# A change to a kernel

A Trainium2 kernel in Tile for eight cores. Each change is traced through the code before it is run; then its result is given, and at the end why.

## The inputs

From the reference program:

~~~python
kernel_name = 'mk_prb_d1_jaxref_r8_a74348'
~~~

The reference program's inputs, by name, type and shape, before any split over the cores:

~~~text
L0_attn_x: bfloat16 [8, 512, 128]
L0_attn_Wqkv: bfloat16 [384, 128]
L0_attn_bqkv: bfloat16 [384]
L0_attn_Wo: bfloat16 [128, 128]
L0_attn_bo: bfloat16 [128]
L0_ffn_Wqkv: bfloat16 [6, 128, 3072]
L0_ffn_q_scale: bfloat16 [6, 64]
L0_ffn_k_scale: bfloat16 [6, 64]
L0_ffn_Wo: bfloat16 [6, 1024, 128]
L0_ffn_ln_g: bfloat16 [6, 128]
L0_ffn_ln_b: bfloat16 [6, 128]
L0_ffn_W1: bfloat16 [6, 128, 682]
L0_ffn_b1: bfloat16 [6, 682]
L0_ffn_W2: bfloat16 [6, 341, 128]
L0_ffn_b2: bfloat16 [6, 128]
~~~

## The kernel

This version passes the check below.

~~~python
import math
import numpy as np
import concourse.bass as bass
import concourse.tile as tile
from concourse import mybir
BF = mybir.dt.bfloat16
F32 = mybir.dt.float32
A = mybir.AluOpType
AF = mybir.ActivationFunctionType
NPBF = mybir.dt.np(BF)
DEPTH, NH, DH, S, D, NI = 6, 16, 64, 512, 128, 341
MB = [(0, 128), (128, 128), (256, 85)]
HT = 256
def input_shard_spec():
    return {"L0_attn_x": (("core_a", "core_b", "hbm"), None, None)}
def _tables():
    half = np.arange(0, DH, 2, dtype=np.float64)
    inv_freq = 1.0 / 10000.0 ** (half / DH)
    t = np.arange(S, dtype=np.float64)
    fr = t[:, None] * inv_freq[None, :]
    base = (half + 0.4 * DH) / (1.4 * DH)
    sc = base[None, :] ** ((t[:, None] - S // 2) / 16.0)
    cos, sin = np.cos(fr).T, np.sin(fr).T
    sc = sc.T
    tab = np.stack([cos * sc, sin * sc, cos / sc, sin / sc], 0)
    tab = np.concatenate([tab, tab, tab, tab], 1)
    return tab.astype(NPBF)
def _masks():
    p = np.arange(128) % 64
    i = np.arange(32)
    ok = (p[:, None] >= i[None, :]) & (p[:, None] <= i[None, :] + 32)
    m = np.where(ok, 0.0, -1e30).astype(np.float32)
    full = np.broadcast_to(m[:, None, None, None, :], (128, 2, 4, 2, 32)).copy()
    first = full.copy()
    first[0:32, 0, :, 0, :] = -1e30
    return np.stack([full, first], 0).reshape(2, 128, 512).astype(NPBF)
def kernel(tc, ins, outs):
    nc = tc.nc
    out = outs[0]
    PS = bass.MemoryType.PSUM
    tabD = nc.inline_tensor(_tables(), name="rot_tables")
    maskD = nc.inline_tensor(_masks(), name="band_masks")
    identD = nc.inline_tensor(np.eye(128).astype(NPBF), name="ident_bf")
    identFD = nc.inline_tensor(np.eye(128).astype(np.float32), name="ident_f32")
    cenD = nc.inline_tensor((np.eye(128) - 1.0 / 128).astype(NPBF), name="center")
    e4 = np.zeros((128, 32), np.float32)
    for p in range(128):
        e4[p, p // 32::4] = 1.0
    e4D = nc.inline_tensor(e4.astype(NPBF), name="onehot_pair")
    bc = np.zeros((128, 4, 128), np.float32)
    for hg in range(4):
        for p in range(128):
            bc[32 * hg + p // 32, hg, p] = 1.0
    bcD = nc.inline_tensor(bc.astype(NPBF), name="onehot_bcast")
    oh = np.zeros((128, 4, 32), np.float32)
    for pr in range(4):
        oh[0:64, pr, pr::8] = 1.0
        oh[64:128, pr, 4 + pr::8] = 1.0
    ohD = nc.inline_tensor(oh.astype(NPBF), name="onehot_head")
    import contextlib
    st = contextlib.ExitStack()
    with st:
        cst = st.enter_context(tc.tile_pool(name="cst", bufs=1))
        wp = st.enter_context(tc.tile_pool(name="wp", bufs=2))
        kp = st.enter_context(tc.tile_pool(name="kp", bufs=2))
        sb = st.enter_context(tc.tile_pool(name="sb", bufs=2))
        sm = st.enter_context(tc.tile_pool(name="sm", bufs=2))
        gen = st.enter_context(tc.tile_pool(name="gen", bufs=3, space=PS))
        pss = st.enter_context(tc.tile_pool(name="pss", bufs=4, space=PS))
        pnd = st.enter_context(tc.tile_pool(name="pnd", bufs=1, space=PS))
        def act(*a, **k):
            return nc.scalar.activation(*a, **k)
        def after(later, earlier):
            tc.add_manual_dep(later.ins, earlier.ins.name,
                              mybir.DependencyInfo(mybir.DependencyClass.NoSync, mybir.DependencyReason.DATA), reason="order")
        drp = st.enter_context(tc.tile_pool(name="drp", bufs=4, space=bass.MemoryType.DRAM))
        nc.scalar.preload_act_table_set("natural_log_exp_and_others")
        x_tok = cst.tile([128, 4, 128], BF, name="x_tok")
        nc.sync.dma_start(x_tok[:], ins["L0_attn_x"][0].rearrange("(c p) d -> p c d", p=128))
        ident = cst.tile([128, 128], BF, name="ident")
        nc.sync.dma_start(ident[:], identD[:, :])
        identF = cst.tile([128, 128], F32, name="identF")
        nc.sync.dma_start(identF[:], identFD[:, :])
        wqkv, wo, w1, w2 = [], [], [], []
        Wq, Wod, W1d, W2d = ins["L0_ffn_Wqkv"], ins["L0_ffn_Wo"], ins["L0_ffn_W1"], ins["L0_ffn_W2"]
        def load_layer(l):
            t = wp.tile([128, 3072], BF, name="wqkv_", tag="wqkv")
            for half in range(2):
                nc.sync.dma_start(t[:, 1024 * half:1024 * half + 1024].rearrange("p (h j) -> p h j", j=32),
                                  Wq[l][:, 0:2048].rearrange("p (h x j) -> p x h j", x=2, j=32)[:, half])
            nc.sync.dma_start(t[:, 2048:3072], Wq[l][:, 2048:3072])
            wqkv.append(t)
            t = wp.tile([128, 8, 128], BF, name="wo_", tag="wo")
            nc.sync.dma_start(t[:], Wod[l].rearrange("(p r) d -> r p d", r=128))
            wo.append(t)
            t = wp.tile([128, 682], BF, name="w1_", tag="w1")
            nc.sync.dma_start(t[:], W1d[l])
            w1.append(t)
            t = wp.tile([128, 3, 128], BF, name="w2_", tag="w2")
            nc.sync.dma_start(t[:, 0:2, :], W2d[l][0:256].rearrange("(m r) d -> r m d", r=128))
            nc.sync.dma_start(t[0:85, 2, :], W2d[l][256:341])
            w2.append(t)
        load_layer(0)
        tabs = cst.tile([128, 4, S], BF, name="tabs")
        nc.sync.dma_start(tabs[:], tabD[:, :, :].rearrange("k p t -> p k t"))
        vp = cst.tile([6, 13, 128], BF, name="vp")
        nc.vector.memset(vp[:], 0.0)
        qs, ks = ins["L0_ffn_q_scale"], ins["L0_ffn_k_scale"]
        for i, src in ((0, qs), (2, ks)):
            for half in range(2):
                nc.scalar.dma_start(vp[:, i + half, :].rearrange("l (g j) -> l g j", j=32),
                                    src[:, 32 * half:32 * half + 32].unsqueeze(1).to_broadcast([6, 4, 32]))
        nc.scalar.dma_start(vp[:, 4, :], ins["L0_ffn_ln_g"][:, :])
        nc.scalar.dma_start(vp[:, 5, :], ins["L0_ffn_ln_b"][:, :])
        nc.scalar.dma_start(vp[:, 6, :], ins["L0_ffn_b2"][:, :])
        b1 = ins["L0_ffn_b1"]
        for m, (o, n) in enumerate(MB):
            nc.scalar.dma_start(vp[:, 7 + m, 0:n], b1[:, o:o + n])
            nc.scalar.dma_start(vp[:, 10 + m, 0:n], b1[:, NI + o:NI + o + n])
        masks = cst.tile([128, 2, 512], BF, name="masks")
        nc.sync.dma_start(masks[:], maskD[:, :, :].rearrange("k p t -> p k t"))
        e4t = cst.tile([128, 32], BF, name="e4t")
        nc.sync.dma_start(e4t[:], e4D[:, :])
        bct = cst.tile([128, 4, 128], BF, name="bct")
        nc.sync.dma_start(bct[:], bcD[:, :, :])
        oht = cst.tile([128, 4, 32], BF, name="oht")
        nc.sync.dma_start(oht[:], ohD[:, :, :])
        cen = cst.tile([128, 128], BF, name="cen")
        nc.sync.dma_start(cen[:], cenD[:, :])
        o128 = cst.tile([128, 128], BF, name="o128")
        nc.vector.memset(o128[:], 1.0 / 128)
        eps = cst.tile([128, 1], F32, name="eps")
        nc.vector.memset(eps[:], 1e-5)
        nb32 = cst.tile([128, 1], F32, name="nb32")
        nc.vector.memset(nb32[:], -32.0 * math.log(2.0))
        nb64 = cst.tile([128, 1], F32, name="nb64")
        nc.vector.memset(nb64[:], -64.0 * math.log(2.0))
        wm = cst.tile([128, 3, 128], BF, name="wm")
        nc.scalar.dma_start(wm[:], ins["L0_attn_Wqkv"][:, :].rearrange("(k p) d -> p k d", p=128))
        wom = cst.tile([128, 16, 32], BF, name="wom")
        nc.gpsimd.memset(wom[:], 0.0)
        nc.scalar.dma_start(wom[:, :, 0:8], ins["L0_attn_Wo"][:, :].rearrange("o (r e) -> o r e", e=8))
        bqk = cst.tile([128, 2, 16], BF, name="bqk")
        nc.gpsimd.memset(bqk[:], 0.0)
        bm = ins["L0_attn_bqkv"][:].rearrange("(r c) -> c r", c=24)
        for g in range(4):
            for i in range(2):
                with nc.allow_non_contiguous_dma(reason="small bias"):
                    nc.scalar.dma_start(bqk[32 * g:32 * g + 8, i, :], bm[8 * i:8 * i + 8, :])
        bv = cst.tile([128, 4, 8], BF, name="bv")
        bvs = ins["L0_attn_bqkv"][:].rearrange("(b g c) -> g b c", g=4, c=24)
        for g in range(4):
            nc.scalar.dma_start(bv[32 * g:32 * g + 32, :, :], bvs[g:g + 1, :, 16:24].to_broadcast([32, 4, 8]))
        bo = cst.tile([128, 1], BF, name="bo")
        nc.scalar.dma_start(bo[:], ins["L0_attn_bo"][:].unsqueeze(1))
        X = [cst.tile([128, S], F32, name=f"X{i}") for i in range(2)]
        xs = [cst.tile([128, S], BF, name=f"xs{i}") for i in range(2)]
        xnT = cst.tile([128, S], BF, name="xnT")
        for t in xs:
            nc.vector.memset(t[64:128, 0:1], 0.0)
        xf = sb.tile([128, 4, 128], F32, name="xf", tag="rd")
        nc.vector.tensor_copy(xf[:], x_tok[:])
        stt = sm.tile([128, 4, 6], F32, name="stt")
        mv = cst.tile([128, 4, 2], F32, name="mv")
        for c in range(4):
            nc.vector.bn_stats(stt[:, c, :], xf[:, c, :])
            nc.vector.bn_aggr(mv[:, c, :], stt[:, c, :])
        rs = cst.tile([128, 4], F32, name="rs")
        nc.scalar.activation(rs[:], mv[:, :, 1], AF.Ln, bias=eps[:])
        nc.scalar.activation(rs[:], rs[:], AF.Exp, scale=-0.5)
        xn = sb.tile([128, 4, 128], F32, name="xn", tag="rd")
        for c in range(4):
            nc.vector.tensor_scalar(xn[:, c, :], xf[:, c, :], mv[:, c, 0:1], rs[:, c:c + 1], A.subtract, A.mult)
            pt = gen.tile([128, 512], F32, name="pt", tag="gen")
            nc.tensor.transpose(pt[:, 0:128], xn[:, c, :], identF[:])
            nc.vector.tensor_copy(X[0][:, 128 * c:128 * c + 128], pt[:, 0:128])
        def shift_copy(Xt, xst, lo, hi):
            nc.vector.tensor_copy(xst[0:64, lo:hi], Xt[0:64, lo:hi])
            a = max(lo, 1)
            nc.vector.tensor_copy(xst[64:128, a:hi], Xt[64:128, a - 1:hi - 1])
        shift_copy(X[0], xs[0], 0, 256)
        shift_copy(X[0], xs[0], 256, 512)
        nc.vector.tensor_copy(xnT[:], X[0][:])
        pv_ = gen.tile([128, 13, 8], BF, name="pv_", tag="gen")
        for i in range(13):
            nc.tensor.transpose(pv_[:, i, 0:6], vp[:, i, :], ident[0:6, 0:6])
        vec = cst.tile([128, 13, 6], F32, name="vec")
        nc.vector.tensor_copy(vec[:], pv_[:, :, 0:6])
        lnb = cst.tile([128, 6], BF, name="lnb")
        nc.vector.tensor_copy(lnb[:], vec[:, 5, :])
        rt, w1g, b1p = [], [], []
        def prep_layer(l):
            if l > 0:
                load_layer(l)
            t = wp.tile([128, 8, S], BF, name="rt_", tag="rt")
            for k in range(2):
                for half in range(2):
                    nc.vector.tensor_scalar(t[:, 4 * k + half, :], tabs[:, 2 * k, :], vec[:, 2 * k + half, l:l + 1], None, A.mult)
                    nc.vector.tensor_scalar(t[:, 4 * k + 2 + half, :], tabs[:, 2 * k + 1, :], vec[:, 2 * k + half, l:l + 1],
                                            -1.0 if half else 1.0, A.mult, A.mult)
            rt.append(t)
            t = wp.tile([128, 682], BF, name="w1g_", tag="w1g")
            nc.vector.tensor_scalar(t[:], w1[l][:], vec[:, 4, l:l + 1], None, A.mult)
            w1g.append(t)
            pb = gen.tile([128, 6], F32, name="pb", tag="gen")
            for m, (o, n) in enumerate(MB):
                nc.tensor.matmul(pb[0:n, m:m + 1], lhsT=w1[l][:, o:o + n], rhs=lnb[:, l:l + 1], start=True, stop=True)
                nc.tensor.matmul(pb[0:n, 3 + m:4 + m], lhsT=w1[l][:, NI + o:NI + o + n], rhs=lnb[:, l:l + 1], start=True, stop=True)
            t = wp.tile([128, 6], F32, name="b1p_", tag="b1p")
            for m, (o, n) in enumerate(MB):
                nc.vector.tensor_tensor(t[0:n, m:6:3], pb[0:n, m:6:3], vec[0:n, 7 + m:13:3, l], A.add)
            b1p.append(t)
        K = [kp.tile([128, 2, 4, 32 + S], BF, name="K", tag="K") for i in range(2)]
        for t in K:
            nc.gpsimd.memset(t[:, :, :, 0:32], 0.0)
        vnat_prev = {}
        def half_stream(hf):
            lo = HT * hf
            for l in range(DEPTH):
                W = wqkv[l]
                xsl = xs[0]
                Kt = K[l % 2]
                raws = []
                n2 = gen.tile([128, 2, HT], F32, name="n2", tag="gen")
                for kind in range(2):
                    raw = sb.tile([128, 2, 4, HT], BF, name="raw", tag="raw", bufs=3)
                    for j in range(2):
                        for half in range(2):
                            ps = gen.tile([128, 2, HT], F32, name="psqk", tag="gen")
                            for i in range(2):
                                col = 1024 * half + 512 * kind + 128 * (2 * j + i)
                                nc.tensor.matmul(ps[:, i, :], lhsT=W[:, col:col + 128], rhs=xsl[:, lo:lo + HT], start=True, stop=True)
                            act(raw[:, half, 2 * j:2 * j + 2, :], ps[:], AF.Copy)
                        sq = sb.tile([128, 2, 2, HT], BF, name="sq", tag="sq", bufs=2)
                        nc.vector.tensor_tensor(sq[:], raw[:, :, 2 * j:2 * j + 2, :], raw[:, :, 2 * j:2 * j + 2, :], A.mult)
                        for half in range(2):
                            for i in range(2):
                                hg = 2 * j + i
                                nc.tensor.matmul(n2[32 * hg:32 * hg + 32, kind, :], lhsT=e4t[:], rhs=sq[:, half, i, :],
                                                 start=(half == 0), stop=(half == 1), tile_position=(0, 32 * hg), skip_group_check=True)
                    raws.append(raw)
                    yield
                n2s = sm.tile([128, 2, HT], F32, name="n2s")
                nc.vector.tensor_scalar(n2s[:], n2[:], 1e-24, None, A.max)
                act(n2s[:], n2s[:], AF.Ln)
                rc = sm.tile([128, 2, HT], BF, name="rc")
                act(rc[:], n2s[:], AF.Exp, scale=-0.5)
                rbs = []
                for kind in range(2):
                    rb = sb.tile([128, 4, HT], BF, name="rb", tag="rb", bufs=3)
                    for j in range(2):
                        pb_ = gen.tile([128, 2, HT], F32, name="pb_", tag="gen")
                        for i in range(2):
                            nc.tensor.matmul(pb_[:, i, :], lhsT=bct[:, 2 * j + i, :], rhs=rc[:, kind, :], start=True, stop=True)
                        act(rb[:, 2 * j:2 * j + 2, :], pb_[:], AF.Copy)
                    rbs.append(rb)
                def table(k):
                    return rt[l][:, k:k + 2, lo:lo + HT].unsqueeze(2).to_broadcast([128, 2, 4, HT])
                def norm(kind):
                    return rbs[kind][:].unsqueeze(1).to_broadcast([128, 2, 4, HT])
                Ks = Kt[:, :, :, 32 + lo:32 + lo + HT]
                m2 = sb.tile([128, 2, 4, HT], BF, name="m2", tag="m2", bufs=1)
                nc.vector.tensor_tensor(Ks, raws[1][:], table(4), A.mult)
                nc.vector.tensor_tensor(m2[:], raws[1][:], table(6), A.mult)
                for half in range(2):
                    nc.vector.tensor_tensor(Ks[:, half], Ks[:, half], m2[:, 1 - half], A.add)
                yield
                vns, vss = [], []
                for cc in range(HT // 128):
                    c = lo // 128 + cc
                    vn = sb.tile([128, 1024], BF, name="vn", tag="vn", bufs=4)
                    for j in range(2):
                        pv = gen.tile([128, 512], F32, name="psv", tag="gen")
                        nc.tensor.matmul(pv[:], lhsT=xsl[:, 128 * c:128 * c + 128],
                                         rhs=W[:, 2048 + 512 * j:2560 + 512 * j], start=True, stop=True)
                        act(vn[:, 512 * j:512 * j + 512], pv[:], AF.Copy)
                    vs = sb.tile([128, 1024], BF, name="vs", tag="vs", bufs=3)
                    nc.sync.dma_start(vs[32:128, :], vn[0:96, :])
                    if c == 0:
                        nc.gpsimd.memset(vs[0:32, :], 0.0)
                    else:
                        nc.sync.dma_start(vs[0:32, :], vnat_prev[(l, c - 1)][96:128, :])
                    vnat_prev[(l, c)] = vn
                    vns.append(vn)
                    vss.append(vs)
                nc.vector.tensor_tensor(raws[0][:], raws[0][:], norm(0), A.mult)
                qa = sb.tile([128, 2, 4, HT], BF, name="qa", tag="qa", bufs=2)
                qb = sb.tile([128, 2, 4, HT], BF, name="qb", tag="qb", bufs=2)
                nc.vector.tensor_tensor(Ks, Ks, norm(1), A.mult)
                nc.vector.tensor_tensor(qa[:], raws[0][:], table(0), A.mult)
                nc.vector.tensor_tensor(qb[:], raws[0][:], table(2), A.mult)
                yield
                att = sb.tile([128, 8, HT], BF, name="att", tag="att", bufs=2)
                pT = sb.tile([128, 4, 2, 4, 2, 32], BF, name="pT", tag="pT", bufs=2)
                sss = []
                for g in range(4):
                    ss = pss.tile([128, 2, 4, 2, 32], F32, name="ss", tag="ss")
                    nc.tensor.matmul(ss[:].rearrange("p c a b t -> p (c a b t)"), lhsT=ident[:],
                                     rhs=masks[:, 1 if lo == 0 else 0, :], start=True, stop=False, skip_group_check=True)
                    sss.append(ss)
                for cc in range(2):
                    for hg in range(4):
                        for par in range(2):
                            for half, qt, qh in ((0, qa, 0), (1, qa, 1), (0, qb, 1), (1, qb, 0)):
                                for rg in range(2):
                                    for g in range(4):
                                        k0 = lo + 128 * cc + 32 * par + 64 * rg
                                        q0 = 128 * cc + 64 * rg + 32 * par
                                        nc.tensor.matmul(sss[g][64 * rg:64 * rg + 64, cc, hg, par, :],
                                                         lhsT=Kt[32 * g:32 * g + 32, half, hg, k0:k0 + 64],
                                                         rhs=qt[32 * g:32 * g + 32, qh, hg, q0:q0 + 32],
                                                         start=False, stop=(qt is qb and half == 1), tile_position=(32 * g, 64 * rg), skip_group_check=True)
                dn = gen.tile([128, 2, 64], F32, name="dn", tag="gen")
                for g in range(4):
                    act(pT[:, g], sss[g][:], AF.Exp, scale=8.0)
                for hg in range(4):
                    for g in range(4):
                        cg = 64 * (g % 2) + 32 * (g // 2)
                        nc.tensor.matmul(dn[cg:cg + 32], lhsT=oht[:, hg, :], rhs=pT[:, g, :, hg].rearrange("p c b t -> p c (b t)"),
                                         start=(hg == 0), stop=(hg == 3), tile_position=(0, cg), skip_group_check=True)
                dl = sm.tile([128, 2, 64], F32, name="dl")
                act(dl[:], dn[:], AF.Ln, scale=2.0 ** -32)
                dx = sm.tile([128, 2, 64], BF, name="dx")
                act(dx[:], dl[:], AF.Exp, scale=-1.0, bias=nb32[:])
                dd = drp.tile([128, 128], BF, name="dd")
                nc.sync.dma_start(dd[:, :], dx[:].rearrange("p c t -> p (c t)"))
                rd = sb.tile([128, 2, 2, 4, 2, 64], BF, name="rd", tag="rd", bufs=2)
                for hh in range(2):
                    src = dd[64 * hh:64 * hh + 64, :].rearrange("(o q x) t -> o q (x t)", o=1, q=2)[:, :, 0:1024]
                    nc.sync.dma_start(rd[64 * hh:64 * hh + 64].rearrange("p q r a c t -> p q (r a c t)"), src.to_broadcast([64, 2, 1024]))
                yield
                for cc in range(HT // 128):
                    pos = [pss.tile([128, 8, 64], F32, name="po", tag="ss") for _ in range(2)]
                    for pair in range(8):
                        for par in range(2):
                            vt = vns[cc] if par else vss[cc]
                            for rg in range(2):
                                for hh in range(2):
                                    nc.tensor.matmul(pos[rg][64 * hh:64 * hh + 64, pair, 32 * par:32 * par + 32],
                                                     lhsT=vt[64 * rg:64 * rg + 64, 128 * pair + 64 * hh:128 * pair + 64 * hh + 64],
                                                     rhs=pT[64 * rg:64 * rg + 64, 2 * (pair % 2) + hh, cc, pair // 2, par, :],
                                                     start=True, stop=True, tile_position=(64 * rg, 64 * hh), skip_group_check=True)
                    for rg in range(2):
                        nc.vector.tensor_tensor(att[:, :, 128 * cc + 64 * rg:128 * cc + 64 * rg + 64].rearrange("p (a q) t -> p q a t", q=2),
                                                pos[rg][:].rearrange("p (a q) t -> p q a t", q=2), rd[:, :, rg, :, cc], A.mult)
                yield
                pw = gen.tile([128, HT], F32, name="pw", tag="gen")
                for pair in range(8):
                    nc.tensor.matmul(pw[:], lhsT=wo[l][:, pair, :], rhs=att[:, pair, :], start=(pair == 0), stop=(pair == 7))
                Xa, Xb = X[0], X[1]
                nc.vector.tensor_tensor(Xb[:, lo:lo + HT], pw[:], Xa[:, lo:lo + HT], A.add)
                xf_ = xs[1]
                shift_copy(Xb, xf_, lo, lo + HT)
                pl = gen.tile([128, 2, HT], F32, name="pl", tag="gen")
                nc.tensor.matmul(pl[:, 0, :], lhsT=cen[:], rhs=xf_[:, lo:lo + HT], start=True, stop=True)
                sq2 = sm.tile([128, HT], BF, name="sq2")
                act(sq2[:], pl[:, 0, :], AF.Square)
                nc.tensor.matmul(pl[:, 1, :], lhsT=o128[:], rhs=sq2[:], start=True, stop=True)
                lv = sm.tile([128, HT], F32, name="lv")
                act(lv[:], pl[:, 1, :], AF.Ln, bias=eps[:])
                rv = sm.tile([128, HT], F32, name="rv")
                act(rv[:], lv[:], AF.Exp, scale=-0.5)
                xh = sm.tile([128, HT], BF, name="xh")
                nc.vector.tensor_tensor(xh[:], pl[:, 0, :], rv[:], A.mult)
                yield
                hT = sb.tile([128, 3, HT], BF, name="hT", tag="hT", bufs=2)
                for m, (o, n) in enumerate(MB):
                    ph = gen.tile([128, 2, HT], F32, name="ph", tag="gen")
                    nc.tensor.matmul(ph[0:n, 1, :], lhsT=w1g[l][:, NI + o:NI + o + n], rhs=xh[:], start=True, stop=True)
                    nc.tensor.matmul(ph[0:n, 0, :], lhsT=w1g[l][:, o:o + n], rhs=xh[:], start=True, stop=True)
                    gl = sm.tile([128, HT], BF, name="gl", bufs=3)
                    gi_ = act(gl[0:n, :], ph[0:n, 1, :], AF.Gelu, bias=b1p[l][0:n, 3 + m:4 + m])
                    nc.vector.scalar_tensor_tensor(hT[0:n, m, :], ph[0:n, 0, :], b1p[l][0:n, m:m + 1], gl[0:n, :], A.add, A.mult)
                pre = nc.scalar.preload_act_table_set("natural_log_exp_and_others")
                after(pre, gi_)
                p2 = gen.tile([128, HT], F32, name="p2", tag="gen")
                for m, (o, n) in enumerate(MB):
                    nc.tensor.matmul(p2[:], lhsT=w2[l][0:n, m, :], rhs=hT[0:n, m, :], start=(m == 0), stop=(m == 2))
                nc.vector.scalar_tensor_tensor(Xa[:, lo:lo + HT], p2[:], vec[:, 6, l:l + 1], Xb[:, lo:lo + HT], A.add, A.add)
                if l < DEPTH - 1:
                    shift_copy(Xa, xs[0], lo, lo + HT)
                yield
        attnT = cst.tile([128, S], F32, name="attnT")
        def main_attn():
            wT = cst.tile([128, 16, 24], BF, name="wT")
            for k in range(3):
                pt = gen.tile([128, 128], BF, name="ptb", tag="gen")
                nc.tensor.transpose(pt[:], wm[:, k, :], ident[:])
                nc.vector.tensor_copy(wT[:].rearrange("p r c -> p (r c)")[:, 128 * k:128 * k + 128], pt[:])
            wqp = cst.tile([128, 2, 16, 32], BF, name="wqp")
            nc.gpsimd.memset(wqp[:], 0.0)
            for i in range(2):
                nc.vector.tensor_copy(wqp[:, i, :, 0:8], wT[:, :, 8 * i:8 * i + 8])
            xv = xnT[:].rearrange("p (a g t) -> p g a t", g=4, t=32)
            qk = [cst.tile([128, 4, 16, 32], BF, name=f"qkm{i}") for i in range(2)]
            for i in range(2):
                for r8 in range(4):
                    ps = pss.tile([128, 4, 128], F32, name="pmq", tag="ss")
                    for r in range(4):
                        for g in range(4):
                            nc.tensor.matmul(ps[32 * g:32 * g + 32, r, :], lhsT=wqp[:, i, 4 * r8 + r, :], rhs=xv[:, g],
                                             start=True, stop=True, tile_position=(0, 32 * g), skip_group_check=True)
                    nc.vector.tensor_tensor(qk[i][:, :, 4 * r8:4 * r8 + 4, :].rearrange("p a r t -> p r a t"),
                                            ps[:].rearrange("p r (a t) -> p r a t", t=32),
                                            bqk[:, i, 4 * r8:4 * r8 + 4].unsqueeze(2).unsqueeze(3).to_broadcast([128, 4, 4, 32]), A.add)
            vm = cst.tile([128, 16, 4, 32], BF, name="vm")
            nc.gpsimd.memset(vm[:], 0.0)
            ps = pss.tile([128, 16, 4, 8], F32, name="pmv", tag="ss")
            for h in range(16):
                for rho in range(4):
                    nc.tensor.matmul(ps[32 * rho:32 * rho + 32, h], lhsT=xnT[:, 32 * h:32 * h + 32],
                                     rhs=wT[:, rho:16:4, 16:24], start=True, stop=True, tile_position=(0, 32 * rho), skip_group_check=True)
            nc.vector.tensor_tensor(vm[:, :, :, 0:8], ps[:], bv[:].unsqueeze(1).to_broadcast([128, 16, 4, 8]), A.add)
            ones32 = cst.tile([128, 32], BF, name="ones32")
            nc.vector.memset(ones32[:], 1.0)
            woT = cst.tile([128, 16, 128], BF, name="woT")
            for r4 in range(4):
                pt = pss.tile([128, 4, 128], F32, name="pmw", tag="ss")
                for r in range(4):
                    for g in range(4):
                        nc.tensor.matmul(pt[32 * g:32 * g + 32, r, :], lhsT=wom[:, 4 * r4 + r, :], rhs=ident[:],
                                         start=True, stop=True, tile_position=(0, 32 * g), skip_group_check=True)
                nc.vector.tensor_copy(woT[:, 4 * r4:4 * r4 + 4, :], pt[:])
            bof = cst.tile([128, 1], F32, name="bof")
            nc.vector.tensor_copy(bof[:], bo[:])
            vals = cst.tile([128, 4, 16, 32], BF, name="vals")
            yield
            vflat = vals[:].rearrange("p a r t -> p a (r t)")
            for a in range(4):
                for qh in range(2):
                    nd = pnd.tile([128, 2, 256], F32, name="nd", tag="nd")
                    for g in range(4):
                        h = 4 * a + g
                        qv = qk[0][32 * g:32 * g + 32, a, 8 * qh:8 * qh + 8, :].rearrange("p r t -> p (r t)")
                        for b2 in range(2):
                            s_ = pss.tile([128, 2, 256], F32, name="pms", tag="ss")
                            for j in range(2):
                                b = 2 * b2 + j
                                nc.tensor.matmul(s_[:, j, :], lhsT=qk[1][32 * g:32 * g + 32, a, 4 * b:4 * b + 4, :].rearrange("p r t -> p (r t)"),
                                                 rhs=qv, start=True, stop=True, tile_position=(32 * g, 0))
                            pe = sb.tile([128, 2, 256], BF, name="pe", tag="pe", bufs=3)
                            act(pe[:], s_[:], AF.Exp, scale=1.0 / math.sqrt(8.0))
                            for j in range(2):
                                b = 2 * b2 + j
                                nc.tensor.matmul(nd[32 * g:32 * g + 32, 0, :], lhsT=vm[:, h, b, :], rhs=pe[:, j, :], start=(b == 0), stop=False,
                                                 tile_position=(0, 32 * g), skip_group_check=True)
                                nc.tensor.matmul(nd[32 * g:32 * g + 32, 1, :], lhsT=ones32[:], rhs=pe[:, j, :], start=False, stop=(b == 3),
                                                 tile_position=(0, 32 * g), skip_group_check=True)
                            yield
                    l_ = sm.tile([128, 256], F32, name="l_", bufs=1)
                    act(l_[:], nd[:, 1, :], AF.Ln, scale=2.0 ** -64)
                    act(l_[:], l_[:], AF.Exp, scale=-1.0, bias=nb64[:])
                    nc.vector.tensor_tensor(vflat[:, a, 256 * qh:256 * qh + 256], nd[:, 0, :], l_[:], A.mult)
            for g in range(4):
                pg = pnd.tile([128, 4, 32], F32, name="pg", tag="nd")
                for r in range(16):
                    nc.tensor.matmul(pg[:], lhsT=woT[32 * g:32 * g + 32, r, :], rhs=vals[32 * g:32 * g + 32, :, r, :],
                                     start=(r == 0), stop=(r == 15), tile_position=(32 * g, 0))
                nc.vector.tensor_scalar(attnT[:].rearrange("p (a g t) -> p g a t", g=4, t=32)[:, g], pg[:], bof[:], None, A.add)
        NSTEP = 8
        prep_layer(0)
        sa, sb_, sm_ = half_stream(0), half_stream(1), main_attn()
        LAG = 4
        if True:
            for i in range(NSTEP * DEPTH + LAG):
                if i % NSTEP == NSTEP // 2 and i // NSTEP + 1 < DEPTH:
                    prep_layer(i // NSTEP + 1)
                next(sa, None)
                if i >= LAG:
                    next(sb_, None)
                if i >= 3:
                    next(sm_, None)
            for s_ in (sa, sb_, sm_):
                for _ in s_:
                    pass
        mine = cst.tile([128, 4, 128], BF, name="mine")
        nc.vector.tensor_tensor(attnT[:], attnT[:], X[0][:], A.add)
        for c in range(4):
            pt = gen.tile([128, 128], F32, name="ptf", tag="gen")
            nc.tensor.transpose(pt[:], attnT[:, 128 * c:128 * c + 128], identF[:])
            nc.vector.tensor_tensor(mine[:, c, :], pt[:], x_tok[:, c, :], A.add)
        every = kp.tile([128, 8, 512], BF, name="every", tag="K")
        with tc.collective(replica_groups=[list(range(8))], shared_outs=[every[:]], sems=1) as cc:
            (recv,) = cc.sems
            cc.remote_dma_broadcast_einops(every[:], mine[:].rearrange("p c d -> p (c d)"), remote_sem=recv, repeat="R p f -> S p R f")
            cc.wait_inc(recv, 16, acquire=[every[:]])
        nc.sync.dma_start(out.rearrange("b (c p) d -> p b c d", p=128), every[:].rearrange("p b (c d) -> p b c d", c=4))
~~~

## The check

Each version is built for the chip and then run in the instruction-level simulator with its race detector on. The run must end, and the outputs must be finite and agree with the reference within bounds. A version can fail by a data race, a semaphore race, a deadlock, NaN or inf, wrong values, a read of memory that it has not written, or a refusal by the build. The simulator fills memory that was never written with NaN and refuses most reads of bytes that still belong to an earlier tile. Tile gives a tile its slot at its first write; tiles of one tag take their slots in the order in which the code first writes them, while other ready work may be reordered; a deadlock over slots is found when the kernel is built.

## Change 1, to the kernel above

~~~diff
--- before.py
+++ after.py
@@ -26,13 +26,13 @@
     tab = np.concatenate([tab, tab, tab, tab], 1)
     return tab.astype(NPBF)
 def _masks():
-    p = np.arange(128) % 64
-    i = np.arange(32)
-    ok = (p[:, None] >= i[None, :]) & (p[:, None] <= i[None, :] + 32)
-    m = np.where(ok, 0.0, -1e30).astype(np.float32)
-    full = np.broadcast_to(m[:, None, None, None, :], (128, 2, 4, 2, 32)).copy()
-    first = full.copy()
-    first[0:32, 0, :, 0, :] = -1e30
+    p = np.arange(128)[:, None]
+    i = np.arange(64)[None, :]
+    m0 = np.where((p >= i) & (p <= i + 32), 0.0, -1e30)
+    m1 = np.where((p >= i + 32) & (p <= i + 64), 0.0, -1e30)
+    mf = np.where(p >= 32, m0, -1e30)
+    full = np.broadcast_to(np.stack([m0, m1], 1)[:, None], (128, 4, 2, 64))
+    first = np.broadcast_to(np.stack([mf, m1], 1)[:, None], (128, 4, 2, 64))
     return np.stack([full, first], 0).reshape(2, 128, 512).astype(NPBF)
 def kernel(tc, ins, outs):
     nc = tc.nc
@@ -53,9 +53,8 @@
             bc[32 * hg + p // 32, hg, p] = 1.0
     bcD = nc.inline_tensor(bc.astype(NPBF), name="onehot_bcast")
     oh = np.zeros((128, 4, 32), np.float32)
-    for pr in range(4):
-        oh[0:64, pr, pr::8] = 1.0
-        oh[64:128, pr, 4 + pr::8] = 1.0
+    for hg in range(4):
+        oh[:, hg, hg::4] = 1.0
     ohD = nc.inline_tensor(oh.astype(NPBF), name="onehot_head")
     import contextlib
     st = contextlib.ExitStack()
@@ -259,7 +258,7 @@
                 def norm(kind):
                     return rbs[kind][:].unsqueeze(1).to_broadcast([128, 2, 4, HT])
                 Ks = Kt[:, :, :, 32 + lo:32 + lo + HT]
-                m2 = sb.tile([128, 2, 4, HT], BF, name="m2", tag="m2", bufs=1)
+                m2 = sb.tile([128, 2, 4, HT], BF, name="m2", tag="m2", bufs=2)
                 nc.vector.tensor_tensor(Ks, raws[1][:], table(4), A.mult)
                 nc.vector.tensor_tensor(m2[:], raws[1][:], table(6), A.mult)
                 for half in range(2):
@@ -283,66 +282,69 @@
                     vnat_prev[(l, c)] = vn
                     vns.append(vn)
                     vss.append(vs)
-                nc.vector.tensor_tensor(raws[0][:], raws[0][:], norm(0), A.mult)
+                nc.vector.tensor_tensor(Ks, Ks, norm(1), A.mult)
                 qa = sb.tile([128, 2, 4, HT], BF, name="qa", tag="qa", bufs=2)
-                qb = sb.tile([128, 2, 4, HT], BF, name="qb", tag="qb", bufs=2)
-                nc.vector.tensor_tensor(Ks, Ks, norm(1), A.mult)
+                m2 = sb.tile([128, 2, 4, HT], BF, name="m2", tag="m2", bufs=2)
                 nc.vector.tensor_tensor(qa[:], raws[0][:], table(0), A.mult)
-                nc.vector.tensor_tensor(qb[:], raws[0][:], table(2), A.mult)
+                nc.vector.tensor_tensor(m2[:], raws[0][:], table(2), A.mult)
+                for half in range(2):
+                    nc.vector.tensor_tensor(qa[:, half], qa[:, half], m2[:, 1 - half], A.add)
+                nc.vector.tensor_tensor(qa[:], qa[:], norm(0), A.mult)
                 yield
                 att = sb.tile([128, 8, HT], BF, name="att", tag="att", bufs=2)
-                pT = sb.tile([128, 4, 2, 4, 2, 32], BF, name="pT", tag="pT", bufs=2)
-                sss = []
-                for g in range(4):
-                    ss = pss.tile([128, 2, 4, 2, 32], F32, name="ss", tag="ss")
-                    nc.tensor.matmul(ss[:].rearrange("p c a b t -> p (c a b t)"), lhsT=ident[:],
-                                     rhs=masks[:, 1 if lo == 0 else 0, :], start=True, stop=False, skip_group_check=True)
-                    sss.append(ss)
+                pT = sb.tile([128, 2, 4, 4, 2, 64], BF, name="pT", tag="pT", bufs=2)
+                dn = gen.tile([128, HT], F32, name="dn", tag="gen")
                 for cc in range(2):
+                    c = lo // 128 + cc
+                    sss = []
+                    for g in range(4):
+                        ss = pss.tile([128, 4, 2, 64], F32, name="ss", tag="ss")
+                        nc.tensor.matmul(ss[:].rearrange("p a b t -> p (a b t)"), lhsT=ident[:],
+                                         rhs=masks[:, 1 if c == 0 else 0, :], start=True, stop=False, skip_group_check=True)
+                        sss.append(ss)
                     for hg in range(4):
-                        for par in range(2):
-                            for half, qt, qh in ((0, qa, 0), (1, qa, 1), (0, qb, 1), (1, qb, 0)):
-                                for rg in range(2):
-                                    for g in range(4):
-                                        k0 = lo + 128 * cc + 32 * par + 64 * rg
-                                        q0 = 128 * cc + 64 * rg + 32 * par
-                                        nc.tensor.matmul(sss[g][64 * rg:64 * rg + 64, cc, hg, par, :],
-                                                         lhsT=Kt[32 * g:32 * g + 32, half, hg, k0:k0 + 64],
-                                                         rhs=qt[32 * g:32 * g + 32, qh, hg, q0:q0 + 32],
-                                                         start=False, stop=(qt is qb and half == 1), tile_position=(32 * g, 64 * rg), skip_group_check=True)
-                dn = gen.tile([128, 2, 64], F32, name="dn", tag="gen")
-                for g in range(4):
-                    act(pT[:, g], sss[g][:], AF.Exp, scale=8.0)
-                for hg in range(4):
+                        for j in range(2):
+                            k0 = 128 * c + 32 * j
+                            q0 = 128 * cc + 64 * j
+                            for half in range(2):
+                                for g in range(4):
+                                    nc.tensor.matmul(sss[g][:, hg, j, :], lhsT=Kt[32 * g:32 * g + 32, half, hg, k0:k0 + 128],
+                                                     rhs=qa[32 * g:32 * g + 32, half, hg, q0:q0 + 64],
+                                                     start=False, stop=(half == 1), tile_position=(32 * g, 0), skip_group_check=True)
                     for g in range(4):
-                        cg = 64 * (g % 2) + 32 * (g // 2)
-                        nc.tensor.matmul(dn[cg:cg + 32], lhsT=oht[:, hg, :], rhs=pT[:, g, :, hg].rearrange("p c b t -> p c (b t)"),
-                                         start=(hg == 0), stop=(hg == 3), tile_position=(0, cg), skip_group_check=True)
-                dl = sm.tile([128, 2, 64], F32, name="dl")
+                        act(pT[:, cc, g], sss[g][:], AF.Exp, scale=8.0)
+                    for hg in range(4):
+                        for g in range(4):
+                            cg = 64 * (g % 2) + 32 * (g // 2)
+                            nc.tensor.matmul(dn[cg:cg + 32, 128 * cc:128 * cc + 128], lhsT=oht[:, hg, :], rhs=pT[:, cc, g, hg].rearrange("p j t -> p (j t)"),
+                                             start=(hg == 0), stop=(hg == 3), tile_position=(0, cg), skip_group_check=True)
+                    yield
+                dl = sm.tile([128, HT], F32, name="dl")
                 act(dl[:], dn[:], AF.Ln, scale=2.0 ** -32)
-                dx = sm.tile([128, 2, 64], BF, name="dx")
+                dx = sm.tile([128, HT], BF, name="dx")
                 act(dx[:], dl[:], AF.Exp, scale=-1.0, bias=nb32[:])
-                dd = drp.tile([128, 128], BF, name="dd")
-                nc.sync.dma_start(dd[:, :], dx[:].rearrange("p c t -> p (c t)"))
-                rd = sb.tile([128, 2, 2, 4, 2, 64], BF, name="rd", tag="rd", bufs=2)
+                dd = drp.tile([128, HT], BF, name="dd")
+                nc.sync.dma_start(dd[:, :], dx[:])
+                rd = sb.tile([128, 2, 4, HT], BF, name="rd", tag="rd", bufs=2)
                 for hh in range(2):
-                    src = dd[64 * hh:64 * hh + 64, :].rearrange("(o q x) t -> o q (x t)", o=1, q=2)[:, :, 0:1024]
-                    nc.sync.dma_start(rd[64 * hh:64 * hh + 64].rearrange("p q r a c t -> p q (r a c t)"), src.to_broadcast([64, 2, 1024]))
+                    src = dd[64 * hh:64 * hh + 64, :].rearrange("(o q x) t -> o q (x t)", o=1, q=2)[:, :, 0:4 * HT]
+                    nc.sync.dma_start(rd[64 * hh:64 * hh + 64].rearrange("p q a t -> p q (a t)"), src.to_broadcast([64, 2, 4 * HT]))
                 yield
                 for cc in range(HT // 128):
-                    pos = [pss.tile([128, 8, 64], F32, name="po", tag="ss") for _ in range(2)]
-                    for pair in range(8):
-                        for par in range(2):
-                            vt = vns[cc] if par else vss[cc]
-                            for rg in range(2):
+                    for j in range(2):
+                        po = pss.tile([128, 4, 2, 64], F32, name="po", tag="ss")
+                        vt = vns[cc] if j else vss[cc]
+                        for hg in range(4):
+                            for q in range(2):
                                 for hh in range(2):
-                                    nc.tensor.matmul(pos[rg][64 * hh:64 * hh + 64, pair, 32 * par:32 * par + 32],
-                                                     lhsT=vt[64 * rg:64 * rg + 64, 128 * pair + 64 * hh:128 * pair + 64 * hh + 64],
-                                                     rhs=pT[64 * rg:64 * rg + 64, 2 * (pair % 2) + hh, cc, pair // 2, par, :],
-                                                     start=True, stop=True, tile_position=(64 * rg, 64 * hh), skip_group_check=True)
-                    for rg in range(2):
-                        nc.vector.tensor_tensor(att[:, :, 128 * cc + 64 * rg:128 * cc + 64 * rg + 64].rearrange("p (a q) t -> p q a t", q=2),
-                                                pos[rg][:].rearrange("p (a q) t -> p q a t", q=2), rd[:, :, rg, :, cc], A.mult)
+                                    pair = 2 * hg + q
+                                    nc.tensor.matmul(po[64 * hh:64 * hh + 64, hg, q, :],
+                                                     lhsT=vt[:, 128 * pair + 64 * hh:128 * pair + 64 * hh + 64],
+                                                     rhs=pT[:, cc, 2 * q + hh, hg, j, :],
+                                                     start=True, stop=True, tile_position=(0, 64 * hh), skip_group_check=True)
+                        t0 = 128 * cc + 64 * j
+                        nc.vector.tensor_tensor(att[:, :, t0:t0 + 64].rearrange("p (a q) t -> p q a t", q=2),
+                                                po[:].rearrange("p a q t -> p q a t"), rd[:, :, :, t0:t0 + 64], A.mult)
                 yield
                 pw = gen.tile([128, HT], F32, name="pw", tag="gen")
                 for pair in range(8):
@@ -358,7 +360,7 @@
                 nc.tensor.matmul(pl[:, 1, :], lhsT=o128[:], rhs=sq2[:], start=True, stop=True)
                 lv = sm.tile([128, HT], F32, name="lv")
                 act(lv[:], pl[:, 1, :], AF.Ln, bias=eps[:])
-                rv = sm.tile([128, HT], F32, name="rv")
+                rv = lv
                 act(rv[:], lv[:], AF.Exp, scale=-0.5)
                 xh = sm.tile([128, HT], BF, name="xh")
                 nc.vector.tensor_tensor(xh[:], pl[:, 0, :], rv[:], A.mult)
@@ -387,7 +389,7 @@
                 pt = gen.tile([128, 128], BF, name="ptb", tag="gen")
                 nc.tensor.transpose(pt[:], wm[:, k, :], ident[:])
                 nc.vector.tensor_copy(wT[:].rearrange("p r c -> p (r c)")[:, 128 * k:128 * k + 128], pt[:])
-            wqp = cst.tile([128, 2, 16, 32], BF, name="wqp")
+            wqp = sb.tile([128, 2, 16, 32], BF, name="wqp", tag="vs", bufs=3)
             nc.gpsimd.memset(wqp[:], 0.0)
             for i in range(2):
                 nc.vector.tensor_copy(wqp[:, i, :, 0:8], wT[:, :, 8 * i:8 * i + 8])
@@ -457,7 +459,7 @@
                     nc.tensor.matmul(pg[:], lhsT=woT[32 * g:32 * g + 32, r, :], rhs=vals[32 * g:32 * g + 32, :, r, :],
                                      start=(r == 0), stop=(r == 15), tile_position=(32 * g, 0))
                 nc.vector.tensor_scalar(attnT[:].rearrange("p (a g t) -> p g a t", g=4, t=32)[:, g], pg[:], bof[:], None, A.add)
-        NSTEP = 8
+        NSTEP = 9
         prep_layer(0)
         sa, sb_, sm_ = half_stream(0), half_stream(1), main_attn()
         LAG = 4
~~~

### Trace

1. Hunks in order.
 - `_masks`: bands become 128 keys by 64 queries, still `[2,128,512]`.
 - `oh`: every row now counts, columns `hg::4`.
 - `m2`: bufs 1 to 2.
 - Query path: `qb` goes, a second `m2` comes, the norm moves to the end.
 - Scores: `pT` is `[128,2,4,4,2,64]`, `dn` is `[128,256]` in `gen`, four `ss` per `cc`, and a yield inside the `cc` loop.
 - `dl`, `dx`, `dd`, `rd` are reshaped; `po` is one bank per `(cc,j)`.
 - `rv = lv`; `wqp` moves from `cst` to tag `vs`; `NSTEP` becomes 9.

2. Masks. A key column holds token (column − 32), so with `k0 = 128 * c + 32 * j` row p is token 128c+32j+p−32, and the query is 128c+64j+i. The old rule is a key from 32 behind up to the query itself. For j=0 that is p in [i, i+32], which is `m0`; for j=1 it is p in [i+32, i+64], which is `m1`. At i=63 the top row is 127, inside the tile. The `first` mask removes p<32 at j=0, which are negative tokens, and is chosen by `c == 0`. The stack gives (128,2,64), `[:, None]` and the broadcast give (128,4,2,64), and the reshape fits.

3. K bounds. The row is 544 long. c=0, j=0 reads 0:128, including the zeroed 0:32. c=1, j=1 reads 160:288, and half 0 wrote 32:288. c=2, j=0 reads 256:384, whose first 32 columns come from half 0, traced four steps earlier. c=3, j=1 ends at 544. Every byte has a writer.

4. Query rotation. The old products were K0·(qa0+qb1) and K1·(qa1+qb0). The new line `qa[:, half], qa[:, half], m2[:, 1 - half]` forms the same sums, with the sign already in `rt`. `norm(0)` is shared by both halves, so applying it last is the same apart from bf16 rounding, and the K path already rounds this way.

5. Score matmuls. Does any bank take two row tiles? Row tile `(32 * g, 0)` writes only `sss[g]`, one 2 KiB bank each, four slots in `pss`. The mask matmul has `start=True` over the whole bank on all partitions, so the bits are set; later matmuls use `start=False` and add, as the Trainium skill's PSUM page describes. The mask matmul occupies all row groups, so it is not a neighbouring row tile that could run beside a score matmul. M=128 with K=32 is a legal tile.

6. `dn`. `cg` takes 0, 64, 32, 96, each 32 rows, so all 128 rows are written in both column halves. Does the second `start` at cc=1 harm cc=0? It clears bits over the bank's quadrant but not data, and the cc=0 group closed at hg=3. Row 64hh+32q+m holds head group m%4 = hg. `rd` takes x=0..3 of each 32, so `rd[p,q,hg,t]` is right, and 4*HT = 1024 matches the broadcast shape.

7. PV. `vs` row p is token 128c−32+p (j=0) and `vn` row p is token 128c+p (j=1), matching step 2. `pT[:, cc, 2 * q + hh, hg, j, :]` is the head of pair 2hg+q, as before. The outputs are column tiles 0 and 64 with K=128, each complete with one `start=True`, together covering all of `po`. `rd[:, :, :, t0:t0 + 64]` and `po` rearranged are both [128,2,4,64].

8. Yields. The body now yields at two kinds, K, Q, two `cc`, `rd`, `po`, `xh` and the end: 10, while `NSTEP = 9`. Does preparation still precede use? Prep of layer l is at i=9l−5; stream a enters layer l at 10l. For l=1 that is 4 before 10, for l=5 40 before 50. The loop ends at i=57 with `sa` two steps short and `sb_` in layer 5 after step index 3; the final `for _ in s_` drains `sa`, then `sb_`, keeping half 0 ahead.

9. The mismatch also moves prep before the last readers of layer l−2. `sb_` finishes that layer at 10l−7: 13, 23, 33, 43 against prep at 13, 22, 31, 40. With two `wp` buffers, `b1p[5]`, `w1g[5]`, `wo[5]` and `w2[5]` must wait for reads of layer 3 traced later. Is there a cycle? Data are safe, since a release waits for all accessors. `pb` is first written once `w1[5]` loads, and `w1[3]` was read only in its own prep, so `pb` gets written. It then keeps a `gen` slot until `b1p[5]` can be written, that is until the `ph` work of `sb_` at i=43.

10. Count the three `gen` slots at i=40, the worst trip. Held: `dn` of `sb_` (written at i=38 and 39) and `pb`. The first two `psqk` pass through the third slot, then `n2` takes it. The next `psqk` needs a slot: `act(dl[:], dn[:], AF.Ln` has all its inputs from i=39 and depends on no later `gen` tile, so `dn` leaves. Now `pb`, `n2` and one free slot serve the remaining `psqk` at i=40 and 41. At i=42 `n2s` frees `n2`; `pb_`, `pw` and `pl` share two slots. At i=43 `psv`, then `ph` run and free `b1p[3]`, hence `pb`. No cycle. At i=31 it is `pb`, `n2` and one free; i=22 and i=13 are lighter. Ordinary trips hold `dn` and `n2` together at 10l+4, again leaving one.

11. Other tags. `vs`: at i=3 `sa` takes two, then `wqp` the third; 2·16·32·2 = 2048 B equals `vs`. All `wqp` readers run in that same step. At i=7 `sa` reads its `vs` before `sb_` writes new ones. `pT` lives from 10l+4 to 10l+7 and from 10l+8 to 10l+11, so two buffers serve. `rv = lv` is an in-place Exp; the raw Ln has no other reader.

12. Space, bytes per partition, small tiles rounded to 32.
 - `cst` about 47168.
 - `wp` 2·19936 = 39872.
 - `kp` 2·8704 = 17408.
 - `sb`: rd 8192, raw 12288, sq 4096, rb 6144, m2 8192, vn 8192, vs 6144, qa 8192, att 8192, pT 16384, hT 3072, pe 3072; total 92160.
 - `sm` 16064.
 
 Total 212672. The Trainium skill's SBUF page gives about 208 KiB usable, 212992. It fits by about 320 B. The growth is 1536 B: m2 +4096, qb −8192, pT +8192, rv −2048, wqp −2048, dl +1024, dx +512. PSUM is 3+4+1 = 8 banks.

13. Weighing. Indices, masks and heads agree, and the yield mismatch delays slots without closing a cycle. The riskiest new access is `dn`, held in `gen` across yields while `pb` waits; it closes because `act(dl[:], dn[:], AF.Ln, scale=2.0 ** -32)` needs no later slot. The remaining doubts are the narrow SBUF margin, which would give H, then a slot deadlock, which would give D. The forecast is a pass.

Verdict before the run: it passes the check (chance of passing: 77 in 100).

### Result

The version passed the check.

## Why change 1 passed

A near version was refused by the build:

~~~text
ValueError: Not enough space for pool "sm" with 17.6875 kb per partition, max_allocated=0 in MemoryType.SB. There was 13.84375 kb per partition left
Pool allocated at kernel.py:78
~~~

From that version to this one:

~~~diff
--- before.py
+++ after.py
@@ -361,5 +361,5 @@
                 lv = sm.tile([128, HT], F32, name="lv")
                 act(lv[:], pl[:, 1, :], AF.Ln, bias=eps[:])
-                rv = sm.tile([128, HT], F32, name="rv")
+                rv = lv
                 act(rv[:], lv[:], AF.Exp, scale=-0.5)
                 xh = sm.tile([128, HT], BF, name="xh")
@@ -390,5 +390,5 @@
                 nc.tensor.transpose(pt[:], wm[:, k, :], ident[:])
                 nc.vector.tensor_copy(wT[:].rearrange("p r c -> p (r c)")[:, 128 * k:128 * k + 128], pt[:])
-            wqp = cst.tile([128, 2, 16, 32], BF, name="wqp")
+            wqp = sb.tile([128, 2, 16, 32], BF, name="wqp", tag="vs", bufs=3)
             nc.gpsimd.memset(wqp[:], 0.0)
             for i in range(2):
~~~

The place nearest to breaking is SBUF space. The near version asked for "17.6875 kb" (18112 B) in pool `sm` with "13.84375 kb" (14176 B) left, a shortfall of 3936 B.

Two edits close it:
- `rv = lv` removes a two-buffer tile of 256 F32 values, 2048 B of `sm`, leaving 16064 B asked for.
- `wqp = sb.tile([128, 2, 16, 32], BF, name="wqp", tag="vs", bufs=3)` takes 2048 B out of `cst`. A `vs` tile is also 2048 B, so `sb` does not grow, and 16224 B are left.

The margin is 160 B, and either edit alone leaves 1888 B missing. The rule comes from the message: each pool must fit in what the earlier ones leave.

Both reuses are sound in the code. The Exp runs in place on `lv`, whose Ln values nothing else reads. All readers of `wqp` are traced before the first `yield` of `main_attn`, so its slot goes back to `vs`.

Values hold because `k0 = 128 * c + 32 * j` matches the new masks and the choice between `vss` and `vns`. The ten yields against `NSTEP = 9` close no slot cycle.

On a chip. No chip run of this version is shown, and a pass in the simulator leaves that open.

The trace in hindsight. The forecast was right. Step 12 decided it, with step 11 showing both reuses safe. Step 12 is false in "It fits by about 320 B": the message gives 14176 + 2048 − 16064 = 160 B. Its pool sums recount exactly, `sm` 16064 B included. The limit of 212992 B, taken from the Trainium skill's "≈208 KiB", is therefore 160 B above what the message implies, 212832 B; the printed text does not explain the difference. Steps 8 to 10 recount correctly: ten yields, preparation at 13, 22, 31 and 40. The pass settles both doubts of step 13, the narrow SBUF margin and a slot deadlock.

To carry over. When a change enlarges tiles in a nearly full SBUF, add up each pool in bytes and treat "≈208 KiB" as approximate, since here only 160 B remained. For a tile moved onto another tag or name, check that its size fits that slot and that its last reader is traced before the slot is needed again.
